# A change to a kernel

A Trainium2 kernel in Tile. Each change is traced through the code before it is run; then its result is given, and at the end why.

## The inputs

From the reference program:

~~~python
kernel_name = 'mk_adaln_d1_jaxref_r4_f4c4b8'
_drawn_inputs = setup_inputs
def setup_inputs(seed: int=0):
    np.random.seed(seed)
    _w = jnp.asarray
    def _L0_attn_setup():
        import jax, jax.numpy as jnp
        import numpy as np
        B, N, D_IN, D_OUT, H = (2, 512, 256, 256, 16)
        HEAD_DIM = D_OUT // H
        key = jax.random.key(seed)
        ks = jax.random.split(key, 8)
        s = 0.02
        return {'x': jax.random.normal(ks[0], (B, N, D_IN), dtype=jnp.float32), 'Wq': jax.random.normal(ks[1], (D_IN, D_OUT), dtype=jnp.float32) * s, 'Wk': jax.random.normal(ks[2], (D_IN, D_OUT), dtype=jnp.float32) * s, 'Wv': jax.random.normal(ks[3], (D_IN, D_OUT), dtype=jnp.float32) * s, 'Wo': jax.random.normal(ks[4], (D_OUT, D_OUT), dtype=jnp.float32) * s, 'bo': jnp.zeros((D_OUT,), dtype=jnp.float32), 'w': jax.random.uniform(ks[5], (H,), dtype=jnp.float32), 'v': jax.random.uniform(ks[6], (H,), dtype=jnp.float32)}
    _L0_attn_in = _L0_attn_setup()
    def _L0_ffn_setup():
        import jax, jax.numpy as jnp
        import numpy as np
        B, S, D = (4, 1024, 256)
        DD = 4 * D
        N_EXPERTS = 8
        CAPACITY = 1.0
        LN_EPS = 1e-05
        key = jax.random.key(seed)
        ks = jax.random.split(key, 8)
        s1 = 1.0 / np.sqrt(D)
        s2 = 1.0 / np.sqrt(DD)
        return {'x': jax.random.normal(ks[0], (B, S, D), jnp.float32), 'gate_w': jax.random.normal(ks[1], (N_EXPERTS, D), jnp.float32) * 0.02, 'ln_w': jnp.ones((D,), jnp.float32), 'ln_b': jnp.zeros((D,), jnp.float32), 'fc1s': jax.random.normal(ks[2], (N_EXPERTS, DD, D), jnp.float32) * s1, 'b1s': jax.random.normal(ks[3], (N_EXPERTS, DD), jnp.float32) * s1, 'fc2s': jax.random.normal(ks[4], (N_EXPERTS, D, DD), jnp.float32) * s2, 'b2s': jax.random.normal(ks[5], (N_EXPERTS, D), jnp.float32) * s2}
    _L0_ffn_in = _L0_ffn_setup()
    _L0_c = _w((lambda *s: np.random.randn(*s).astype(np.float32) * 0.05)(2, 256))
    _L0_wmod = _w((lambda *s: np.random.randn(*s).astype(np.float32) * 0.05)(256, 6 * 256) * 256 ** (-0.5))
    _d = {'L0_attn_x': _L0_attn_in['x'], 'L0_attn_Wq': _L0_attn_in['Wq'], 'L0_attn_Wk': _L0_attn_in['Wk'], 'L0_attn_Wv': _L0_attn_in['Wv'], 'L0_attn_Wo': _L0_attn_in['Wo'], 'L0_attn_bo': _L0_attn_in['bo'], 'L0_attn_w': _L0_attn_in['w'], 'L0_attn_v': _L0_attn_in['v'], 'L0_ffn_gate_w': _L0_ffn_in['gate_w'], 'L0_ffn_ln_w': _L0_ffn_in['ln_w'], 'L0_ffn_ln_b': _L0_ffn_in['ln_b'], 'L0_ffn_fc1s': _L0_ffn_in['fc1s'], 'L0_ffn_b1s': _L0_ffn_in['b1s'], 'L0_ffn_fc2s': _L0_ffn_in['fc2s'], 'L0_ffn_b2s': _L0_ffn_in['b2s'], 'L0_c': _L0_c, 'L0_wmod': _L0_wmod}
    _x0 = _d['L0_attn_x']
    _d['L0_attn_x'] = jax.random.normal(jax.random.fold_in(jax.random.key(seed), 1), (2, 2048, 256), dtype=_x0.dtype)
    del _x0
    return _d
def setup_inputs(seed=0):
    import zlib
    import numpy as np
    out = dict(_drawn_inputs(seed))
    spreads = {'L0_attn_bo': (0.0, 0.322), 'L0_ffn_ln_w': (1.0, 0.6), 'L0_ffn_ln_b': (0.0, 2.0)}
    factors = {'L0_attn_Wq': 8.0,
     'L0_attn_Wk': 8.0,
     'L0_attn_Wv': 8.0,
     'L0_attn_Wo': 8.0,
     'L0_attn_w': 8.0,
     'L0_attn_v': 8.0,
     'L0_ffn_b1s': 49.429,
     'L0_ffn_b2s': 64.0}
    for name, (base, spread) in spreads.items():
        noise = np.random.default_rng([zlib.crc32(name.encode()), seed]).standard_normal(out[name].shape)
        drawn = base * np.exp(spread * noise) if base else spread * noise
        out[name] = jnp.asarray(drawn.astype(out[name].dtype))
    for name, factor in factors.items():
        out[name] = (out[name] * factor).astype(out[name].dtype)
    return out
~~~

## The kernel

This version passes the check below. Parts that the changes do not touch are left out, as marked.

~~~python
from contextlib import ExitStack
import concourse.bass as bass
import concourse.tile as tile
from concourse import mybir
from concourse.bass import ds, ts
from concourse.masks import make_identity
from concourse._compat import with_exitstack
FP = mybir.dt.float32
BF = mybir.dt.bfloat16
HP = mybir.dt.float16
I32 = mybir.dt.int32
AF = mybir.ActivationFunctionType
ALU = mybir.AluOpType
AX = mybir.AxisListType
PSUM = bass.MemoryType.PSUM
DRAM = bass.MemoryType.DRAM
P = 128
B = 2
N = 2048
# ... lines 20 to 27 stand in the diff
DC = D // P
E = 8
DF = 4 * D
FC = DF // P
# ... lines 32 to 37 stand in the diff
FAR = 1024.0
def bcast_rows(row: bass.AP, n: int) -> bass.AP:
    return row.rearrange("(o d) -> o d", o=1).broadcast_to([n, row.shape[0]])
def backwards(t: bass.AP, first: int, n: int) -> bass.AP:
    return bass.AP(tensor=t.tensor, offset=t.offset + first, ap=[list(t.ap[0]), [-1, n]])
def col(v: bass.AP) -> bass.AP:
    return v.rearrange("(h o) -> h o", o=1)
@with_exitstack
def adaln_block_kernel(
    ctx: ExitStack,
    tc: tile.TileContext,
    x: bass.AP,
    wq: bass.AP,
    wk: bass.AP,
    wv: bass.AP,
    wo: bass.AP,
    bo: bass.AP,
    rw: bass.AP,
    rv: bass.AP,
    gate_wT: bass.AP,
    ln_w: bass.AP,
    ln_b: bass.AP,
    fc1T: bass.AP,
    b1T: bass.AP,
    fc2T: bass.AP,
    b2: bass.AP,
    cT: bass.AP,
    wmod: bass.AP,
    out: bass.AP,
):
    nc = tc.nc
    xr = x.rearrange("b n d -> (b n) d")
    outr = out.rearrange("b n d -> (b n) d")
    cst = ctx.enter_context(tc.tile_pool(name="cst", bufs=1))
# ... lines 72 to 81 stand in the diff
    nc.scalar.dma_start(out=lnw_sb, in_=ln_w.rearrange("(c p) -> p c", p=P))
    lnb_sb = cst.tile([P, DC], FP, name="lnb_sb")
    nc.scalar.dma_start(out=lnb_sb, in_=ln_b.rearrange("(c p) -> p c", p=P))
    modr = cst.tile([P, B, 4, D], FP, name="modr")
    modc = cst.tile([P, 2, DC, B], FP, name="modc")
    gabo = cst.tile([P, B, D], FP, name="gabo")
# ... lines 88 to 134 stand in the diff
                nc.tensor.matmul(
                    pc[:, m, :], lhsT=wm[:, k, ts(m, P)], rhs=cs[:, k, :],
                    start=(k == 0), stop=(k == DC - 1),
                )
        nc.vector.tensor_copy(modc[:, 0, :, :], pc[:, 0:DC, :])
        nc.vector.tensor_scalar(modc[:, 1, :, :], pc[:, DC : 2 * DC, :], 1.0, None, ALU.add)
        for b in range(B):
            csr = mp.tile([P, DC, P], FP, name=f"csr_{b}", tag="csr", bufs=2)
            for k in range(DC):
                nc.vector.tensor_scalar(csr[:, k, :], ones_f, cs[:, k, b : b + 1], None, ALU.mult)
            for half in range(2):
                pr = ps_m.tile([P, 512], FP, name=f"pr_{b}_{half}", tag="pr")
                for k in range(DC):
                    nc.tensor.matmul(
# ... lines 149 to 158 stand in the diff
                nc.vector.tensor_scalar(sgn, g, 0.0, 2.0, ALU.is_ge, ALU.mult)
# ... lines 160 to 384 stand in the diff
    wp = ctx.enter_context(tc.tile_pool(name="wp", bufs=2))
    fp = ctx.enter_context(tc.tile_pool(name="fp", bufs=2))
    ps_r = ctx.enter_context(tc.tile_pool(name="ps_r", bufs=2, space=PSUM))
    ps_t = ctx.enter_context(tc.tile_pool(name="ps_t", bufs=2, space=PSUM))
    ps_h = ctx.enter_context(tc.tile_pool(name="ps_h", bufs=2, space=PSUM))
    ps_o = ctx.enter_context(tc.tile_pool(name="ps_o", bufs=2, space=PSUM))
    def weights(e: int):
        w1 = wp.tile([P, DC, DF], FP, name=f"w1_{e}", tag="w1")
        nc.sync.dma_start(out=w1, in_=fc1T[e].rearrange("(c p) f -> p c f", p=P))
        w2 = wp.tile([P, FC, D], FP, name=f"w2_{e}", tag="w2")
        nc.sync.dma_start(out=w2, in_=fc2T[e].rearrange("(c p) d -> p c d", p=P))
        b2b = wp.tile([P, D], FP, name=f"b2b_{e}", tag="b2b")
        nc.sync.dma_start(out=b2b, in_=bcast_rows(b2[e], P))
        return w1, w2, b2b
    b1_sb = rt.tile([P, E * FC], FP, name="b1_sb")
    nc.sync.dma_start(out=b1_sb, in_=b1T)
    red = rt.tile([P, NT], FP, name="red")
    nc.vector.tensor_reduce(red, logits, AX.X, ALU.max)
    score = rt.tile([P, NT, E], FP, name="score")
    nc.vector.tensor_tensor(
        score, logits, red.rearrange("p (t o) -> p t o", o=1).broadcast_to([P, NT, E]), ALU.subtract
    )
    nc.scalar.activation(score, score, AF.Exp)
    nc.vector.tensor_reduce(red, score, AX.X, ALU.add)
    nc.vector.reciprocal(red, red)
    nc.vector.tensor_tensor(
        score, score, red.rearrange("p (t o) -> p t o", o=1).broadcast_to([P, NT, E]), ALU.mult
    )
    nc.sync.dma_start(
        out=z_d[:, D:ZW].rearrange("(t p) e -> p t e", p=P), in_=score
    )
    sc_e = rt.tile([P, E, NT], FP, name="sc_e")
    nc.vector.tensor_copy(sc_e, score.rearrange("p t e -> p e t"))
    thr = rt.tile([P, E], I32, name="thr0", tag="thr", bufs=2)
    nc.vector.memset(thr, 0)
    for bit in range(29, -1, -1):
        cand = small.tile([P, E], I32, name=f"cand_{bit}", tag="cand")
        nc.vector.tensor_scalar(cand, thr, 1 << bit, None, ALU.bitwise_or)
        ge = small.tile([P, E, NT], FP, name=f"ge_{bit}", tag="ge")
        nc.vector.tensor_tensor(
            ge,
            sc_e,
            cand.bitcast(FP).rearrange("p (e o) -> p e o", o=1).broadcast_to([P, E, NT]),
            ALU.is_ge,
        )
        cnt = small.tile([P, E], FP, name=f"cnt_{bit}", tag="cnt")
        nc.vector.tensor_reduce(cnt, ge, AX.X, ALU.add)
        pcnt = ps_r.tile([P, E], FP, name=f"pcnt_{bit}", tag="r")
        nc.tensor.matmul(pcnt, lhsT=ones_f, rhs=cnt, start=True, stop=True)
        inc = small.tile([P, E], I32, name=f"inc_{bit}", tag="inc")
        nc.vector.tensor_scalar(inc, pcnt, float(CAP), float(1 << bit), ALU.is_ge, ALU.mult)
        nthr = rt.tile([P, E], I32, name=f"thr_{bit}", tag="thr", bufs=2)
        nc.vector.tensor_tensor(nthr, thr, inc, ALU.bitwise_or)
        thr = nthr
    SEG = 2 * E
    strict = rt.tile([P, P], BF, name="strict")
    nc.gpsimd.memset(strict, 1.0)
    nc.gpsimd.affine_select(
        out=strict, in_=strict, pattern=[[1, P]], compare_op=ALU.is_gt, fill=0.0, base=0,
        channel_multiplier=-1,
    )
    ones_b = rt.tile([P, P], BF, name="ones_b")
    nc.vector.memset(ones_b, 1.0)
    seg = rt.tile([P, SEG, NT], FP, name="seg")
    nc.vector.memset(seg, 1.0)
    nc.vector.memset(seg[:, :, 0:1], 0.0)
    iota_s = rt.tile([P, CAP], HP, name="iota_s")
    nc.gpsimd.iota(
        iota_s, pattern=[[1, CAP]], base=0, channel_multiplier=0,
        allow_small_or_imprecise_dtypes=True,
    )
    tok = rt.tile([P, NT, 2], BF, name="tok")
    nc.gpsimd.iota(
        tok[:, :, 0], pattern=[[1, NT]], base=0, channel_multiplier=0,
        allow_small_or_imprecise_dtypes=True,
    )
    nc.gpsimd.iota(
        tok[:, :, 1], pattern=[[0, NT]], base=0, channel_multiplier=1,
        allow_small_or_imprecise_dtypes=True,
    )
    thr_b = thr.bitcast(FP).rearrange("p (e o) -> p e o", o=1).broadcast_to([P, E, NT])
    hit = rt.tile([P, 2, E, NT], BF, name="hit")
# ... lines 467 to 469 left out
    p_in = ps_r.tile([P, SEG * NT], FP, name="p_in", tag="r")
    nc.tensor.matmul(p_in, lhsT=strict, rhs=hit_f, start=True, stop=True)
    p_all = ps_r.tile([P, SEG * NT], FP, name="p_all", tag="r")
    nc.tensor.matmul(p_all, lhsT=ones_b, rhs=hit_f, start=True, stop=True)
    run = rt.tile([P, SEG, NT], FP, name="run")
    run_f = run.rearrange("p s t -> p (s t)")
    nc.vector.tensor_tensor_scan(
        run_f, seg.rearrange("p s t -> p (s t)"), p_all, 0.0, ALU.mult, ALU.add
    )
    above = rt.tile([P, E, 1], FP, name="above")
    nc.vector.tensor_copy(above, run[:, 0:E, NT - 1 : NT])
    pos = rt.tile([P, 2, E, NT], FP, name="pos")
    pos_f = pos.rearrange("p k e t -> p (k e t)")
    nc.vector.tensor_tensor(pos_f, run_f, p_all, ALU.subtract)
    nc.vector.tensor_tensor(pos_f, pos_f, p_in, ALU.add)
    nc.vector.tensor_tensor(pos[:, 1], pos[:, 1], above.broadcast_to([P, E, NT]), ALU.add)
    take = rt.tile([P, E, NT], FP, name="take")
# ... lines 487 to 489 left out
    slot = rt.tile([P, E, NT], FP, name="slot")
# ... lines 491 to 525 left out
    def expert(e: int, picked, w1, w2, b2b):
        idx, second, zs = picked
        yT = fp.tile([P, DC, CAP], FP, name=f"yT_{e}", tag="yT")
        for f in range(DC):
            tr = ps_t.tile([P, NS, P], FP, name=f"trf_{e}_{f}", tag="t")
# ... lines 531 to 536 left out
        hT = fp.tile([P, FC, CAP], FP, name=f"hT_{e}", tag="hT")
# ... lines 538 to 547 left out
        for s in range(NS):
# ... lines 549 to 552 left out
            gate = fp.tile([P, D], FP, name=f"gate_{e}_{s}", tag="gate")
# ... lines 554 to 557 left out
            po = ps_o.tile([P, D], FP, name=f"pof_{e}_{s}", tag="o")
            for f in range(FC):
                nc.tensor.matmul(
                    po, lhsT=hT[:, f, ts(s, P)], rhs=w2[:, f, :],
# ... lines 562 to 586 left out
def kernel(**inputs):
# ... lines 588 to 612 left out
    for name, a in laid.items():
        a = np.ascontiguousarray(a)
        arrays[f"in_{name}_dram"] = a
        args.append(
            nc.dram_tensor(f"in_{name}_dram", a.shape, mybir.dt.from_np(a.dtype), kind="ExternalInput").ap()
        )
    args.append(nc.dram_tensor("out_0_dram", (B, N, D), FP, kind="ExternalOutput").ap())
# ... lines 620 to 623 left out
~~~

## The check

Each version is built for the chip and then run in the instruction-level simulator with its race detector on. The run must end, and the outputs must be finite and agree with the reference within bounds. A version can fail by a data race, a semaphore race, a deadlock, NaN or inf, wrong values, a read of memory that it has not written, or a refusal by the build. The simulator fills memory that was never written with NaN and refuses most reads of bytes that still belong to an earlier tile. Tile gives a tile its slot at its first write; tiles of one tag take their slots in the order in which the code first writes them, while other ready work may be reordered; a deadlock over slots is found when the kernel is built. The race detector takes semaphore waits and drains, with what follows from them, as order. Queue order serves between TensorE's matmuls and transposes, except in the row-tile case below; on another engine it does not order a compute instruction's write after an earlier compute instruction's read, whatever the distance. It also counts as data races, when nothing orders them, two engines on one PSUM bank and 32-partition quadrant, reads included; two matmuls from different row tiles of one tiling mode into one bank and quadrant; and two Pool instructions in which different Q7 cores both read or both write the same 16 partitions, the cores being counted from each operand's start partition. A wait on an engine's compute instruction covers its earlier compute instructions. Most reads of SBUF or PSUM bytes last written under another tensor's name are refused, padding included.

## Change 1, to the kernel above

~~~diff
--- before.py
+++ after.py
@@ -20,8 +20,9 @@
 D = 256
 H = 16
 HD = D // H
-G = 4
-NG = H // G
+RG = 4
+HG = 2
+VW = HD + 1
 NQ = N // P
 NT = B * NQ
 NTOK = B * N
@@ -32,6 +33,8 @@
 CAP = NTOK // E
 NS = CAP // P
 EPS = 1e-5
+TR = 64
+TH = P // TR
 RW = N + P
 ZW = D + E
 MASKED = -3.0e38
@@ -72,10 +75,15 @@
     dram = ctx.enter_context(tc.tile_pool(name="dram", bufs=1, space=DRAM))
     rhat_d = dram.tile([H, RW], FP, name="rhat_d")
     z_d = dram.tile([NTOK, ZW], FP, name="z_d")
+    q_d = [[dram.tile([P, 512], FP, name=f"q_d_{b}_{i}") for i in range(HG * 4)] for b in range(B)]
+    k_d = [[dram.tile([P, 512], FP, name=f"k_d_{b}_{i}") for i in range(HG * 4)] for b in range(B)]
+    v_d = [[dram.tile([H, 512, VW], FP, name=f"v_d_{b}_{i}") for i in range(4)] for b in range(B)]
     ident = cst.tile([P, P], FP, name="ident")
     make_identity(nc, ident)
     ones_f = cst.tile([P, P], FP, name="ones_f")
     nc.vector.memset(ones_f, 1.0)
+    mhalf = cst.tile([P, 1], FP, name="mhalf")
+    nc.vector.memset(mhalf, -0.5)
     gw_sb = cst.tile([P, DC, E], FP, name="gw_sb")
     nc.scalar.dma_start(out=gw_sb, in_=gate_wT.rearrange("(c p) e -> p c e", p=P))
     lnw_sb = cst.tile([P, DC], FP, name="lnw_sb")
@@ -88,47 +96,69 @@
     logits = cst.tile([P, NT, E], FP, name="logits")
     actx = ctx.enter_context(ExitStack())
     aw = actx.enter_context(tc.tile_pool(name="aw", bufs=1))
-    wq_sb = aw.tile([P, DC, NG * P], FP, name="wq_sb")
-    wk_sb = aw.tile([P, DC, NG * P], FP, name="wk_sb")
-    wv_sb = aw.tile([P, DC, NG * P], FP, name="wv_sb")
-    wo_sb = aw.tile([P, B, NG, D], FP, name="wo_sb")
-    def rstd_of(dst: bass.AP, var: bass.AP):
-        nc.vector.tensor_scalar(dst, var, EPS, None, ALU.add)
-        nc.scalar.activation(dst, dst, AF.Sqrt)
-        nc.vector.reciprocal(dst, dst)
-    nc.scalar.dma_start(out=wq_sb, in_=wq.rearrange("(c p) f -> p c f", p=P))
-    nc.scalar.dma_start(out=wk_sb, in_=wk.rearrange("(c p) f -> p c f", p=P))
-    nc.scalar.dma_start(out=wv_sb, in_=wv.rearrange("(c p) f -> p c f", p=P))
-    mv1 = aw.tile([P, NT, 2], FP, name="mv1")
-    rs1 = aw.tile([P, NT], FP, name="rs1")
-    with tc.tile_pool(name="xs", bufs=3) as xs:
-        for c in range(NT // 4):
-            xt = xs.tile([P, 4, D], FP, name=f"xs_{c}", tag="xs")
-            nc.sync.dma_start(
-                out=xt, in_=xr[ds(c * 512, 512), :].rearrange("(c p) d -> p c d", p=P)
-            )
-            for k in range(4):
-                st = xs.tile([P, 6], FP, name=f"st1_{c}_{k}", tag="st")
-                nc.vector.bn_stats(st, xt[:, k, :])
-                nc.vector.bn_aggr(mv1[:, 4 * c + k, :], st)
-        rstd_of(rs1, mv1[:, :, 1])
+    wq_sb = aw.tile([P, DC, D], FP, name="wq_sb")
+    wk_sb = aw.tile([P, DC, D], FP, name="wk_sb")
+    wv_sb = aw.tile([P, DC, D], FP, name="wv_sb")
+    wo_sb = aw.tile([P, B, HG, D], FP, name="wo_sb")
+    for w, w_sb in ((wq, wq_sb), (wk, wk_sb), (wv, wv_sb)):
+        for c in range(DC):
+            nc.scalar.dma_start(
+                out=w_sb[:, c, :].rearrange("p (h f) -> p h f", f=HD),
+                in_=w[ts(c, P), :].rearrange("p (h f) -> p h f", f=32)[:, :, 0:HD],
+            )
     with tc.tile_pool(name="mod", bufs=1) as mp, tc.tile_pool(
         name="ps_m", bufs=2, space=PSUM
     ) as ps_m:
+        ct = mp.tile([P, DC, B], FP, name="ct")
+        nc.sync.dma_start(out=ct, in_=cT.rearrange("(c p) b -> p c b", p=P))
+        vw = mp.tile([P, 2], FP, name="vw")
+        for h in range(H):
+            for i, s in ((0, rv), (1, rw)):
+                nc.sync.dma_start(out=vw[ts(h, P // H), i : i + 1], in_=bcast_rows(s[h : h + 1], P // H))
         wm = mp.tile([P, DC, 6 * D], FP, name="wm")
         nc.sync.dma_start(out=wm, in_=wmod.rearrange("(c p) f -> p c f", p=P))
-        ct = mp.tile([P, DC, B], FP, name="ct")
-        nc.sync.dma_start(out=ct, in_=cT.rearrange("(c p) b -> p c b", p=P))
-        wor = mp.tile([P, NG, D], FP, name="wor")
-        nc.scalar.dma_start(out=wor, in_=wo.rearrange("(g p) f -> p g f", p=P))
+        wor = mp.tile([P, HG, D], FP, name="wor")
+        for h in range(H):
+            nc.scalar.dma_start(out=wor[ts(h % 8, HD), h // 8, :], in_=wo[ds(32 * h, HD), :])
         bob = mp.tile([P, D], FP, name="bob")
-        nc.sync.dma_start(out=bob, in_=bcast_rows(bo, P))
+        nc.scalar.dma_start(out=bob, in_=bcast_rows(bo, P))
         sg = mp.tile([P, DC, B], FP, name="sg")
         nc.scalar.activation(sg, ct, AF.Exp, scale=-1.0)
         nc.vector.tensor_scalar(sg, sg, 1.0, None, ALU.add)
         nc.vector.reciprocal(sg, sg)
         cs = mp.tile([P, DC, B], FP, name="cs")
         nc.vector.tensor_tensor(cs, ct, sg, ALU.mult)
+        RC = N * H // P
+        negw = mp.tile([P, 1], FP, name="negw")
+        nc.vector.tensor_scalar(negw, vw[:, 1:2], -1.0, None, ALU.mult)
+        ev = mp.tile([P, 1], FP, name="ev")
+        nc.scalar.activation(ev, vw[:, 0:1], AF.Exp)
+        nc.vector.tensor_scalar(ev, ev, 1.0, None, ALU.add)
+        row = mp.tile([P, 1], I32, name="row")
+        nc.gpsimd.iota(row, pattern=[[0, 1]], base=0, channel_multiplier=1)
+        nc.vector.tensor_scalar(row, row, P // H - 1, None, ALU.bitwise_and)
+        first = mp.tile([P, 1], FP, name="first")
+        nc.vector.tensor_copy(first, row)
+        nc.vector.tensor_scalar(first, first, float(RC), None, ALU.mult)
+        dist = mp.tile([P, RC], FP, name="dist")
+        nc.gpsimd.iota(
+            dist, pattern=[[1, RC]], base=0, channel_multiplier=0,
+            allow_small_or_imprecise_dtypes=True,
+        )
+        nc.vector.tensor_scalar(dist, dist, first, None, ALU.add)
+        rd = mp.tile([P, RC], FP, name="rd")
+        nc.scalar.activation(rd, dist, AF.Exp, bias=vw[:, 0:1], scale=negw)
+        nc.vector.tensor_scalar(rd, rd, 1.0, None, ALU.add)
+        nc.vector.reciprocal(rd, rd)
+        nc.vector.tensor_scalar(rd, rd, ev, 1.0 / float(HD) ** 0.5, ALU.mult, ALU.mult)
+        none = mp.tile([H, P - 1], FP, name="none")
+        nc.vector.memset(none, 0.0)
+        nc.sync.dma_start(out=rhat_d[:, 0 : P - 1], in_=none)
+        for h in range(H):
+            r = rhat_d[h, P - 1 : P - 1 + N]
+            nc.sync.dma_start(
+                out=r.rearrange("(c t) -> c t", t=RC), in_=rd[ts(h, P // H), :]
+            )
         pc = ps_m.tile([P, 2 * DC, B], FP, name="pc", tag="pc", bufs=1)
         for m in range(2 * DC):
             for k in range(DC):
@@ -149,10 +179,10 @@
                         pr, lhsT=csr[:, k, :], rhs=wm[:, k, ds(2 * D + half * 512, 512)],
                         start=(k == 0), stop=(k == DC - 1),
                     )
-                nc.vector.tensor_copy(
+                nc.scalar.copy(
                     modr[:, b, 2 * half : 2 * half + 2, :].rearrange("p s d -> p (s d)"), pr
                 )
-            nc.vector.tensor_scalar(modr[:, b, 2, :], modr[:, b, 2, :], 1.0, None, ALU.add)
+            nc.gpsimd.tensor_scalar(modr[:, b, 2, :], modr[:, b, 2, :], 1.0, None, ALU.add)
             for s in (0, 3):
                 g = modr[:, b, s, :]
                 sgn = mp.tile([P, D], FP, name=f"sgn_{b}_{s}", tag="sgn", bufs=2)
@@ -160,225 +190,410 @@
                 nc.vector.scalar_tensor_tensor(g, g, -1.0, g, ALU.mult, ALU.max)
                 nc.vector.tensor_scalar(g, g, 0.25, None, ALU.max)
                 nc.vector.scalar_tensor_tensor(g, sgn, 1.0, g, ALU.subtract, ALU.mult)
-            nc.vector.tensor_tensor(gabo[:, b, :], modr[:, b, 0, :], bob, ALU.mult)
-            for g in range(NG):
+            nc.gpsimd.tensor_tensor(gabo[:, b, :], modr[:, b, 0, :], bob, ALU.mult)
+            for g in range(HG):
                 nc.gpsimd.tensor_tensor(
                     wo_sb[:, b, g, :], wor[:, g, :], modr[:, b, 0, :], ALU.mult
                 )
-        vw = mp.tile([H, 2], FP, name="vw")
-        nc.sync.dma_start(out=vw[:, 0:1], in_=col(rv))
-        nc.sync.dma_start(out=vw[:, 1:2], in_=col(rw))
-        negw = mp.tile([H, 1], FP, name="negw")
-        nc.vector.tensor_scalar(negw, vw[:, 1:2], -1.0, None, ALU.mult)
-        ev = mp.tile([H, 1], FP, name="ev")
-        nc.scalar.activation(ev, vw[:, 0:1], AF.Exp)
-        nc.vector.tensor_scalar(ev, ev, 1.0, None, ALU.add)
-        dist = mp.tile([H, N], FP, name="dist")
-        nc.gpsimd.iota(
-            dist, pattern=[[1, N]], base=0, channel_multiplier=0,
-            allow_small_or_imprecise_dtypes=True,
-        )
-        rh = mp.tile([H, RW], FP, name="rh")
-        nc.vector.memset(rh, 0.0)
-        rd = rh[:, P - 1 : P - 1 + N]
-        nc.scalar.activation(rd, dist, AF.Exp, bias=vw[:, 0:1], scale=negw)
-        nc.vector.tensor_scalar(rd, rd, 1.0, None, ALU.add)
-        nc.vector.reciprocal(rd, rd)
-        nc.vector.tensor_scalar(
-            rd, rd, ev, 1.0 / float(HD) ** 0.5, ALU.mult, ALU.mult
-        )
-        nc.sync.dma_start(out=rhat_d, in_=rh)
     xin = actx.enter_context(tc.tile_pool(name="xin", bufs=2))
     stat = actx.enter_context(tc.tile_pool(name="stat", bufs=2))
-    hTp = actx.enter_context(tc.tile_pool(name="hTp", bufs=1))
-    qkv = actx.enter_context(tc.tile_pool(name="qkv", bufs=5))
-    tabp = actx.enter_context(tc.tile_pool(name="tabp", bufs=5))
-    sp = actx.enter_context(tc.tile_pool(name="sp", bufs=6))
-    ptp = actx.enter_context(tc.tile_pool(name="ptp", bufs=3))
-    x1p = actx.enter_context(tc.tile_pool(name="x1p", bufs=1))
+    hTp = actx.enter_context(tc.tile_pool(name="hTp", bufs=2))
+    ev_p = actx.enter_context(tc.tile_pool(name="ev_p", bufs=3))
+    krp = actx.enter_context(tc.tile_pool(name="krp", bufs=2))
+    qrp = actx.enter_context(tc.tile_pool(name="qrp", bufs=2))
+    vhp = actx.enter_context(tc.tile_pool(name="vhp", bufs=3))
+    tabp = actx.enter_context(tc.tile_pool(name="tabp", bufs=2))
+    sp = actx.enter_context(tc.tile_pool(name="sp", bufs=3))
+    PTB = 6
+    ptp = actx.enter_context(tc.tile_pool(name="ptp", bufs=PTB))
+    avp = actx.enter_context(tc.tile_pool(name="avp", bufs=2))
+    cxp = actx.enter_context(tc.tile_pool(name="cxp", bufs=1))
     ep = actx.enter_context(tc.tile_pool(name="ep", bufs=2))
-    ps_sc = actx.enter_context(tc.tile_pool(name="ps_sc", bufs=4, space=PSUM))
+    ps_sc = actx.enter_context(tc.tile_pool(name="ps_sc", bufs=1, space=PSUM))
     ps_tr = actx.enter_context(tc.tile_pool(name="ps_tr", bufs=2, space=PSUM))
-    ps_av = actx.enter_context(tc.tile_pool(name="ps_av", bufs=1, space=PSUM))
-    ps_po = actx.enter_context(tc.tile_pool(name="ps_po", bufs=1, space=PSUM))
-    def ln1_apply(b: int):
-        hT = hTp.tile([P, DC, N], FP, name=f"hT_{b}", tag="hT")
-        for c in range(NQ // 4):
-            trs = [
-                ps_tr.tile([P, 4, P], FP, name=f"tr1_{b}_{c}_{f}", tag="tr") for f in range(DC)
-            ]
+    ps_av = actx.enter_context(tc.tile_pool(name="ps_av", bufs=2, space=PSUM))
+    def rstd_of(dst: bass.AP, var: bass.AP, name: str):
+        v = stat.tile(list(dst.shape), FP, name=f"rv_{name}", tag="rv")
+        t = stat.tile(list(dst.shape), FP, name=f"rt_{name}", tag="rt")
+        r = stat.tile(list(dst.shape), FP, name=f"rr_{name}", tag="rr")
+        nc.gpsimd.tensor_scalar(v, var, EPS, None, ALU.add)
+        nc.gpsimd.tensor_tensor(r, v, mhalf.broadcast_to(list(dst.shape)), ALU.pow)
+        nc.gpsimd.tensor_tensor(t, r, r, ALU.mult)
+        nc.gpsimd.tensor_tensor(t, t, v, ALU.mult)
+        nc.gpsimd.tensor_scalar(t, t, -0.5, 1.5, ALU.mult, ALU.add)
+        nc.gpsimd.tensor_tensor(dst, r, t, ALU.mult)
+    def prologue(b: int, c: int):
+        u = f"{b}_{c}"
+        s = {}
+        def load():
+            s["x"] = xin.tile([P, 4, D], FP, name=f"xt_{u}", tag="xt")
+            nc.sync.dma_start(
+                out=s["x"], in_=xr[ds(b * N + c * 512, 512), :].rearrange("(k p) d -> p k d", p=P)
+            )
+        def stats():
+            s["mv"] = stat.tile([P, 4, 2], FP, name=f"mv1_{u}", tag="mv1")
+            s["rs"] = stat.tile([P, 4], FP, name=f"rs1_{u}", tag="rs1")
             for k in range(4):
-                t = b * NQ + 4 * c + k
-                xt = xin.tile([P, D], FP, name=f"xt_{t}", tag="xt", bufs=4)
-                nc.sync.dma_start(out=xt, in_=xr[ts(t, P), :])
+                st = stat.tile([P, 6], FP, name=f"st1_{u}_{k}", tag="st")
+                nc.vector.bn_stats(st, s["x"][:, k, :])
+                nc.vector.bn_aggr(s["mv"][:, k, :], st)
+            rstd_of(s["rs"], s["mv"][:, :, 1], f"1_{u}")
+        def apply():
+            for k in range(4):
                 nc.vector.tensor_scalar(
-                    xt, xt, mv1[:, t, 0:1], rs1[:, t : t + 1], ALU.subtract, ALU.mult
-                )
-                for f in range(DC):
-                    nc.tensor.transpose(trs[f][:, k, :], xt[:, ts(f, P)], ident)
-            for f in range(DC):
-                nc.vector.tensor_scalar(
-                    hT[:, f, ts(c, 512)],
-                    trs[f].rearrange("p c t -> p (c t)"),
-                    modc[:, 1, f, b : b + 1],
-                    modc[:, 0, f, b : b + 1],
-                    ALU.mult,
-                    ALU.add,
-                )
-        return hT
-    def project(b: int, g: int, hT):
-        qs, ks, vs = [], [], []
-        for c in range(N // 512):
-            for w_sb, tag, dst in ((wq_sb, "q", qs), (wk_sb, "k", ks)):
-                pp = ps_sc.tile([P, 512], FP, name=f"p{tag}_{b}_{g}_{c}", tag="sc")
+                    s["x"][:, k, :], s["x"][:, k, :], s["mv"][:, k, 0:1], s["rs"][:, k : k + 1],
+                    ALU.subtract, ALU.mult,
+                )
+            s["hT"] = hTp.tile([P, DC, 512], FP, name=f"hT_{u}", tag="hT")
+        def turn(f: int):
+            tr = ps_tr.tile([P, 4, P], FP, name=f"tr1_{u}_{f}", tag="tr")
+            for k in range(4):
+                nc.tensor.transpose(tr[:, k, :], s["x"][:, k, ts(f, P)], ident)
+            nc.scalar.activation(
+                s["hT"][:, f, :], tr.rearrange("p c t -> p (c t)"), AF.Identity,
+                bias=modc[:, 0, f, b : b + 1], scale=modc[:, 1, f, b : b + 1],
+            )
+        def qk(g: int, w_sb, dst, tag: str):
+            pp = ps_tr.tile([P, 512], FP, name=f"p{tag}_{u}_{g}", tag="tr")
+            for k in range(DC):
+                nc.tensor.matmul(
+                    pp, lhsT=w_sb[:, k, ts(g, P)], rhs=s["hT"][:, k, :],
+                    start=(k == 0), stop=(k == DC - 1),
+                )
+            t = ev_p.tile([P, 512], FP, name=f"{tag}_{u}_{g}", tag="qk", bufs=2)
+            nc.scalar.copy(t, pp)
+            nc.sync.dma_start(out=dst[b][g * 4 + c], in_=t)
+        def val(k2: int):
+            pv = ps_tr.tile([P, 2, D], FP, name=f"pv_{u}_{k2}", tag="tr")
+            for i in range(2):
                 for k in range(DC):
                     nc.tensor.matmul(
-                        pp, lhsT=w_sb[:, k, ts(g, P)], rhs=hT[:, k, ts(c, 512)],
+                        pv[:, i, :], lhsT=s["hT"][:, k, ts(2 * k2 + i, P)], rhs=wv_sb[:, k, :],
                         start=(k == 0), stop=(k == DC - 1),
                     )
-                t = qkv.tile([P, 512], FP, name=f"{tag}_{b}_{g}_{c}", tag=tag)
-                nc.scalar.copy(t, pp)
-                dst.append(t)
-            pv = ps_sc.tile([P, 4, P], FP, name=f"pv_{b}_{g}_{c}", tag="sc")
-            for k4 in range(4):
-                for k in range(DC):
-                    nc.tensor.matmul(
-                        pv[:, k4, :],
-                        lhsT=hT[:, k, ts(4 * c + k4, P)],
-                        rhs=wv_sb[:, k, ts(g, P)],
-                        start=(k == 0), stop=(k == DC - 1),
-                    )
-            vt = qkv.tile([P, 4, P], FP, name=f"v_{b}_{g}_{c}", tag="v")
-            nc.scalar.copy(vt, pv)
-            vs.append(vt)
-        return qs, ks, vs
-    def table(b: int, h: int):
+            vt = ev_p.tile([P, 2, H, VW], FP, name=f"vt_{u}_{k2}", tag="vt", bufs=2)
+            nc.gpsimd.memset(vt[:, :, :, HD:VW], 1.0)
+            nc.scalar.copy(vt[:, :, :, 0:HD], pv.rearrange("p k (h f) -> p k h f", f=HD))
+            for i in range(2):
+                nc.sync.dma_start(
+                    out=v_d[b][c][:, ts(2 * k2 + i, P), :].rearrange("h p f -> p h f"),
+                    in_=vt[:, i, :, :],
+                )
+        work = [load, stats, apply]
+        work += [lambda f=f: turn(f) for f in range(DC)]
+        for g in range(HG):
+            work.append(lambda g=g: qk(g, wq_sb, q_d, "q"))
+            work.append(lambda g=g: qk(g, wk_sb, k_d, "k"))
+        work += [lambda k2=k2: val(k2) for k2 in range(2)]
+        return work
+    def head_inputs(b: int, h: int):
+        g, i = h // 8, h % 8
+        kr = krp.tile([P, N], FP, name=f"kr_{b}_{h}", tag="kr")
+        qr = qrp.tile([P, N], FP, name=f"qr_{b}_{h}", tag="qr")
+        for c in range(4):
+            for r in range(RG):
+                nc.sync.dma_start(
+                    out=kr[ds(32 * r, HD), ts(c, 512)], in_=k_d[b][g * 4 + c][ts(i, HD), :]
+                )
+                nc.sync.dma_start(
+                    out=qr[ds(32 * r, HD), ts(c, 512)], in_=q_d[b][g * 4 + c][ts(i, HD), :]
+                )
         tb = tabp.tile([P, N], FP, name=f"tb_{b}_{h}", tag="tab")
-        r = rhat_d[h, :]
-        src = bass.AP(tensor=r.tensor, offset=r.offset, ap=[[1, P], [1, N]])
-        nc.sync.dma_start(out=tb, in_=src)
-        return tb
-    def attend(b: int, g: int, q: int, qs, ks, vs, tabs, x1):
-        n = (q + 1) * P
-        u = f"{b}_{g}_{q}"
-        ss = [sp.tile([P, N], FP, name=f"s_{u}_{j}", tag="s") for j in range(G)]
-        nm = stat.tile([P, G], FP, name=f"nm_{u}", tag="nm", bufs=3)
-        sm = stat.tile([P, G], FP, name=f"sm_{u}", tag="sm", bufs=3)
-        for c in range((n + 511) // 512):
-            w = min(512, n - 512 * c)
-            for j in range(G):
-                sc = ps_sc.tile([P, 512], FP, name=f"sc_{u}_{j}_{c}", tag="sc")
+        row = rhat_d[h, :]
+        nc.sync.dma_start(
+            out=tb, in_=bass.AP(tensor=row.tensor, offset=row.offset, ap=[[1, P], [1, N]])
+        )
+        vh = vhp.tile([P, NQ * VW + 16], FP, name=f"vh_{b}_{h}", tag="vh")
+        nc.gpsimd.memset(vh[:, NQ * VW :], 0.0)
+        for c in range(4):
+            nc.sync.dma_start(
+                out=vh[:, ds(4 * c * VW, 4 * VW)].rearrange("p (k f) -> p k f", f=VW),
+                in_=v_d[b][c][h].rearrange("(k p) f -> p k f", p=P),
+            )
+        return kr, qr, tb, vh
+    def epilogue(b: int, g: int, cx, last: bool):
+        u = f"{b}_{g}"
+        s = {}
+        _, sb, cb1, gb = (modr[:, b, i, :] for i in range(4))
+        tt = nc.vector.tensor_tensor if last else nc.gpsimd.tensor_tensor
+        def load():
+            s["x1"] = ep.tile([P, 4, D], FP, name=f"x1_{u}", tag="x1")
+            nc.sync.dma_start(
+                out=s["x1"], in_=xr[ds(b * N + g * 512, 512), :].rearrange("(k p) d -> p k d", p=P)
+            )
+            for k in range(4):
+                nc.gpsimd.tensor_tensor(s["x1"][:, k, :], s["x1"][:, k, :], gabo[:, b, :], ALU.add)
+            s["mv2"] = stat.tile([P, 4, 2], FP, name=f"mv2_{u}", tag="mv2")
+            s["mv3"] = stat.tile([P, 4, 2], FP, name=f"mv3_{u}", tag="mv3")
+            s["rs2"] = stat.tile([P, 4], FP, name=f"rs2_{u}", tag="rs2")
+            s["rs3"] = stat.tile([P, 4], FP, name=f"rs3_{u}", tag="rs3")
+            s["h2"] = ep.tile([P, 4, D], FP, name=f"h2_{u}", tag="h2", bufs=1)
+        def turn(k: int):
+            tr = ps_tr.tile([P, HG, P], FP, name=f"trc_{u}_{k}", tag="tr")
+            for f in range(HG):
+                nc.tensor.transpose(tr[:, f, :], cx[:, 4 * g + k, ts(f, P)], ident)
+            s["cT"] = ep.tile([P, HG, P], FP, name=f"cT_{u}_{k}", tag="cT")
+            nc.scalar.copy(s["cT"], tr)
+        def project(k: int):
+            po = ps_tr.tile([P, D], FP, name=f"po_{u}_{k}", tag="tr")
+            for f in range(HG):
                 nc.tensor.matmul(
-                    sc[:, :w],
-                    lhsT=qs[q // 4][32 * j : 32 * j + HD, ts(q % 4, P)],
-                    rhs=ks[c][32 * j : 32 * j + HD, :w],
-                    start=True, stop=True,
-                )
-                nc.vector.scalar_tensor_tensor(
-                    ss[j][:, ds(512 * c, w)], sc[:, :w], 0.0,
-                    backwards(tabs[j], n - 1 - 512 * c, w), ALU.max, ALU.mult,
-                )
-        for j in range(G):
-            s = ss[j]
-            nc.vector.tensor_reduce(nm[:, j : j + 1], s[:, :n], AX.X, ALU.max, negate=True)
-            nc.gpsimd.affine_select(
-                out=s[:, ts(q, P)], in_=s[:, ts(q, P)], pattern=[[-1, P]],
-                compare_op=ALU.is_ge, fill=MASKED, base=0, channel_multiplier=1,
-            )
-            nc.scalar.activation(
-                s[:, :n], s[:, :n], AF.Exp, bias=nm[:, j : j + 1], accum_out=sm[:, j : j + 1]
-            )
-        av = ps_av.tile([P, P], FP, name=f"av_{u}", tag="av")
-        for j in range(G):
-            for k0 in range(0, q + 1, 4):
-                kn = min(4, q + 1 - k0)
-                tr = ps_tr.tile([P, 4, P], FP, name=f"tr_{u}_{j}_{k0}", tag="tr")
-                for k in range(kn):
-                    nc.tensor.transpose(tr[:, k, :], ss[j][:, ts(k0 + k, P)], ident)
-                pt = ptp.tile([P, 4, P], FP, name=f"pt_{u}_{j}_{k0}", tag="pt")
-                nc.scalar.copy(pt[:, :kn, :], tr[:, :kn, :])
-                for k in range(kn):
-                    nc.tensor.matmul(
-                        av[ts(j, 32), :],
-                        lhsT=vs[k0 // 4][:, k, ts(j, 32)],
-                        rhs=pt[:, k, :],
-                        start=(k0 + k == 0), stop=(k0 + k == q),
-                    )
-        rc = stat.tile([P, G], FP, name=f"rc_{u}", tag="rc", bufs=3)
-        nc.vector.reciprocal(rc, sm)
-        rx = ep.tile([P, G, 32], FP, name=f"rx_{u}", tag="rx")
-        nc.gpsimd.tensor_copy(
-            rx, rc.rearrange("p (j o) -> p j o", o=1).broadcast_to([P, G, 32])
-        )
-        trr = ps_tr.tile([P, 4, P], FP, name=f"trr_{u}", tag="tr")
-        nc.tensor.transpose(trr[:, 0, :], rx.rearrange("p j o -> p (j o)"), ident)
-        rT = ep.tile([P, P], FP, name=f"rT_{u}", tag="rT")
-        nc.scalar.copy(rT, trr[:, 0, :])
-        cT_sb = ep.tile([P, P], FP, name=f"cT_{u}", tag="cTu")
-        nc.vector.tensor_tensor(cT_sb, av, rT, ALU.mult)
-        po = ps_po.tile([P, D], FP, name=f"po_{u}", tag="po")
-        nc.tensor.matmul(po, lhsT=cT_sb, rhs=wo_sb[:, b, g, :], start=True, stop=True)
-        nc.vector.tensor_tensor(x1[:, q, :], po, x1[:, q, :], ALU.add)
-    def epilogue(b: int, x1, mv):
-        _, sb, cb1, gb = (modr[:, b, s, :] for s in range(4))
-        rs = stat.tile([P, NQ], FP, name=f"rs2_{b}", tag="rs2")
-        rstd_of(rs, mv[:, :, 1])
-        halves = [
-            sp.tile([P, NQ // 2, D], FP, name=f"h2_{b}_{i}", tag="s") for i in range(2)
-        ]
-        h2s = [halves[t // (NQ // 2)][:, t % (NQ // 2), :] for t in range(NQ)]
-        mv3 = stat.tile([P, NQ, 2], FP, name=f"mv3_{b}", tag="mv3")
-        pg = ps_av.tile([P, NQ, E], FP, name=f"pg_{b}", tag="av")
-        for t in range(NQ):
-            h2 = h2s[t]
+                    po, lhsT=s["cT"][:, f, :], rhs=wo_sb[:, b, f, :],
+                    start=(f == 0), stop=(f == HG - 1),
+                )
+            x1 = s["x1"][:, k, :]
+            nc.vector.tensor_tensor(x1, po, x1, ALU.add)
+            st = stat.tile([P, 6], FP, name=f"st2_{u}_{k}", tag="st")
+            nc.vector.bn_stats(st, x1)
+            nc.vector.bn_aggr(s["mv2"][:, k, :], st)
+            if k == 3:
+                rstd_of(s["rs2"], s["mv2"][:, :, 1], f"2_{u}")
+        def modulate(k: int):
+            x1, h2 = s["x1"][:, k, :], s["h2"][:, k, :]
             nc.vector.tensor_scalar(
-                h2, x1[:, t, :], mv[:, t, 0:1], rs[:, t : t + 1], ALU.subtract, ALU.mult
-            )
-            nc.vector.tensor_tensor(h2, h2, cb1, ALU.mult)
-            nc.vector.tensor_tensor(h2, h2, sb, ALU.add)
-            base = ep.tile([P, D], FP, name=f"base_{b}_{t}", tag="row", bufs=4)
+                h2, x1, s["mv2"][:, k, 0:1], s["rs2"][:, k : k + 1], ALU.subtract, ALU.mult
+            )
+            tt(h2, h2, cb1, ALU.mult)
+            tt(h2, h2, sb, ALU.add)
+            base = ep.tile([P, D], FP, name=f"base_{u}_{k}", tag="row", bufs=3)
             nc.gpsimd.tensor_tensor(base, h2, gb, ALU.mult)
-            nc.gpsimd.tensor_tensor(base, base, x1[:, t, :], ALU.add)
-            nc.sync.dma_start(out=outr[ds(b * N + t * P, P), :], in_=base)
-            st = stat.tile([P, 6], FP, name=f"st3_{b}_{t}", tag="st")
+            nc.gpsimd.tensor_tensor(base, base, x1, ALU.add)
+            nc.sync.dma_start(out=outr[ds(b * N + (4 * g + k) * P, P), :], in_=base)
+        def score(k: int):
+            h2 = s["h2"][:, k, :]
+            st = stat.tile([P, 6], FP, name=f"st3_{u}_{k}", tag="st")
             nc.vector.bn_stats(st, h2)
-            nc.vector.bn_aggr(mv3[:, t, :], st)
-            tr = ps_tr.tile([P, 4, P], FP, name=f"trg_{b}_{t}", tag="tr")
+            nc.vector.bn_aggr(s["mv3"][:, k, :], st)
+            tr = ps_tr.tile([P, DC, P], FP, name=f"trg_{u}_{k}", tag="tr")
             for f in range(DC):
                 nc.tensor.transpose(tr[:, f, :], h2[:, ts(f, P)], ident)
-            hT2 = ep.tile([P, DC, P], FP, name=f"hT2_{b}_{t}", tag="hT2")
-            nc.scalar.copy(hT2, tr[:, :DC, :])
+            s["hT2"] = ep.tile([P, DC, P], FP, name=f"hT2_{u}_{k}", tag="cT")
+            nc.scalar.copy(s["hT2"], tr)
+        def gate(k: int):
+            pg = ps_tr.tile([P, E], FP, name=f"pg_{u}_{k}", tag="tr")
             for f in range(DC):
                 nc.tensor.matmul(
-                    pg[:, t, :], lhsT=hT2[:, f, :], rhs=gw_sb[:, f, :],
+                    pg, lhsT=s["hT2"][:, f, :], rhs=gw_sb[:, f, :],
                     start=(f == 0), stop=(f == DC - 1),
                 )
-        nc.vector.tensor_copy(logits[:, ts(b, NQ), :], pg)
-        rs3 = stat.tile([P, NQ], FP, name=f"rs3_{b}", tag="rs3")
-        rstd_of(rs3, mv3[:, :, 1])
-        for t in range(NQ):
-            z = ep.tile([P, D], FP, name=f"z_{b}_{t}", tag="row", bufs=4)
+            nc.scalar.copy(logits[:, b * NQ + 4 * g + k, :], pg)
+            if k == 3:
+                rstd_of(s["rs3"], s["mv3"][:, :, 1], f"3_{u}")
+        def rows(k: int):
+            z = ep.tile([P, D], FP, name=f"z_{u}_{k}", tag="row", bufs=3)
             nc.vector.tensor_scalar(
-                z, h2s[t], mv3[:, t, 0:1], rs3[:, t : t + 1], ALU.subtract, ALU.mult
-            )
-            nc.sync.dma_start(out=z_d[ds(b * N + t * P, P), 0:D], in_=z)
-    for b in range(B):
-        hT = ln1_apply(b)
-        x1 = x1p.tile([P, NQ, D], FP, name=f"x1_{b}", tag="x1")
-        nc.sync.dma_start(out=x1, in_=x[b].rearrange("(t p) d -> p t d", p=P))
-        for t in range(NQ):
-            nc.gpsimd.tensor_tensor(x1[:, t, :], x1[:, t, :], gabo[:, b, :], ALU.add)
-        mv = stat.tile([P, NQ, 2], FP, name=f"mv2_{b}", tag="mv2")
-        for g in range(NG):
-            qs, ks, vs = project(b, g, hT)
-            tabs = [table(b, G * g + j) for j in range(G)]
-            for q in range(NQ):
-                attend(b, g, q, qs, ks, vs, tabs, x1)
-                if g == NG - 1:
-                    st = stat.tile([P, 6], FP, name=f"st2_{b}_{q}", tag="st")
-                    nc.vector.bn_stats(st, x1[:, q, :])
-                    nc.vector.bn_aggr(mv[:, q, :], st)
-        epilogue(b, x1, mv)
+                z, s["h2"][:, k, :], s["mv3"][:, k, 0:1], s["rs3"][:, k : k + 1],
+                ALU.subtract, ALU.mult,
+            )
+            nc.sync.dma_start(out=z_d[ds(b * N + (4 * g + k) * P, P), 0:D], in_=z)
+        work = [load]
+        for k in range(4):
+            work += [lambda k=k: turn(k), lambda k=k: project(k)]
+        work += [lambda k=k: modulate(k) for k in range(4)]
+        for k in range(4):
+            work += [lambda k=k: score(k), lambda k=k: gate(k)]
+        work += [lambda k=k: rows(k) for k in range(4)]
+        return work
+    PACKS = [[0, 1, 2, 3], [4, 5], [6, 7]] + [[q] for q in range(8, NQ)]
+    units = [(b, h, qs) for b in range(B) for h in range(H) for qs in PACKS]
+    TB = 4 * TH
+    inputs = {}
+    ctxs = {}
+    groups = {}
+    sums = {}
+    queues = [[] for _ in range(RG)]
+    order = []
+    live = []
+    rounds = []
+    closing = []
+    fillers = []
+    def scores(i: int):
+        b, h, qs = units[i]
+        kr, qr, tb, _ = inputs[b, h]
+        sc = ps_sc.tile([P, RG, 512], FP, name=f"sc_{i}", tag="sc")
+        s = sp.tile([P, N], FP, name=f"s_{i}", tag="s")
+        m = stat.tile([P, 4], FP, name=f"m_{i}", tag="m", bufs=3)
+        at, spans = 0, []
+        for q in qs:
+            w = P * (q + 1) // RG
+            for r in range(RG):
+                nc.tensor.matmul(
+                    sc[:, r, ds(at, w)],
+                    lhsT=qr[ds(32 * r, HD), ts(q, P)],
+                    rhs=kr[ds(32 * r, HD), ts(r, w)],
+                    start=True, stop=True,
+                )
+            spans.append((q, at, w))
+            at += w
+        for j, (q, at, w) in enumerate(spans):
+            n = RG * w
+            rev = bass.AP(
+                tensor=tb.tensor, offset=tb.offset + n - 1, ap=[list(tb.ap[0]), [-w, RG], [-1, w]]
+            )
+            nc.vector.tensor_tensor_reduce(
+                out=s[:, ds(RG * at, n)].rearrange("p (r w) -> p r w", w=w),
+                in0=sc[:, :, ds(at, w)], in1=rev, scale=1.0, scalar=0.0,
+                op0=ALU.mult, op1=ALU.max, accum_out=m[:, j : j + 1],
+            )
+        for j, (q, at, w) in enumerate(spans):
+            n = RG * w
+            nc.vector.tensor_scalar(
+                s[:, ds(RG * at, n)], s[:, ds(RG * at, n)], 0.0, m[:, j : j + 1],
+                ALU.max, ALU.subtract,
+            )
+            diag = s[:, ds(RG * at + n - P, P)]
+            nc.gpsimd.affine_select(
+                out=diag, in_=diag, pattern=[[-1, P]],
+                compare_op=ALU.is_ge, fill=MASKED, base=0, channel_multiplier=1,
+            )
+        blocks = [(q, kt) for q in qs for kt in range(q + 1)]
+        pt = {}
+        for k0 in range(0, len(blocks), TB):
+            rounds.append((i, s, pt, blocks, k0, min(TB, len(blocks) - k0)))
+    def turn_round():
+        i, s, pt, blocks, k0, kn = rounds.pop(0)
+        b, h, qs = units[i]
+        if k0 == 0:
+            while len(live) >= PTB - 1:
+                products(4)
+            pt["t"] = ptp.tile([P, 16, P], FP, name=f"pt_{i}", tag="pt")
+            pt["left"] = len(blocks)
+            live.append(pt)
+        trs = [
+            ps_tr.tile([P, TB, TR], FP, name=f"tr_{i}_{k0}_{a}", tag="tr") for a in range(TH)
+        ]
+        for k in range(kn):
+            for a in range(TH):
+                nc.tensor.transpose(
+                    trs[a][:, k, :], s[ts(a, TR), ts(k0 + k, P)], ident[ts(a, TR), ts(a, TR)]
+                )
+        for a in range(TH):
+            nc.scalar.activation(
+                pt["t"][:, ds(k0, kn), ts(a, TR)], trs[a][:, :kn, :], AF.Exp
+            )
+        for k in range(k0, k0 + kn):
+            q, kt = blocks[k]
+            g = q // 4
+            if (b, h, g) not in groups:
+                groups[b, h, g] = dict(left=sum(4 * g + j + 1 for j in range(4)), id=(b, h, g))
+                order.append(groups[b, h, g])
+            j = q % 4 if h % 2 == 0 else 3 - q % 4
+            queues[j].append((groups[b, h, g], q, kt, pt, k))
+    def products(n: int, full: bool = False):
+        done = 0
+        while done < n:
+            ok = [j for j in range(RG) if queues[j] and queues[j][0][0] in order[:2]]
+            if not ok or (full and len(ok) < RG):
+                break
+            for j in ok:
+                grp, q, kt, pt, k = queues[j].pop(0)
+                b, h, g = grp["id"]
+                if "av" not in grp:
+                    grp["av"] = ps_av.tile([P, P], FP, name=f"av_{b}_{h}_{g}", tag="av")
+                vh = inputs[b, h][3]
+                nc.tensor.matmul(
+                    grp["av"][ds(32 * j, 32), :],
+                    lhsT=vh[:, ds(kt * VW, 32)], rhs=pt["t"][:, k, :],
+                    start=(kt == 0), stop=(kt == q),
+                )
+                done += 1
+                pt["left"] -= 1
+                if pt["left"] == 0:
+                    live.remove(pt)
+                grp["left"] -= 1
+                if grp["left"] == 0:
+                    order.remove(grp)
+                    grp["sb"] = avp.tile([P, P], FP, name=f"avs_{b}_{h}_{g}", tag="avs", bufs=3)
+                    nc.scalar.copy(grp["sb"], grp["av"])
+                    closing.append([grp, 0])
+        return done
+    def close_groups():
+        for c in list(closing):
+            grp, stage = c
+            b, h, g = grp["id"]
+            u = f"{b}_{h}_{g}"
+            if stage == 0:
+                tr = ps_tr.tile([P, RG, 32], FP, name=f"trs_{u}", tag="tr")
+                nc.tensor.transpose(tr.rearrange("p j f -> p (j f)"), grp["sb"], ident)
+                if (b, h) not in sums:
+                    sums[b, h] = [avp.tile([P, NQ, VW], FP, name=f"cs_{b}_{h}", tag="cs"), 0]
+                nc.scalar.copy(sums[b, h][0][:, ts(g, 4), :], tr[:, :, 0:VW])
+                sums[b, h][1] += 1
+            else:
+                closing.remove(c)
+                if sums[b, h][1] < 4 and h < H - 1:
+                    continue
+                if h == 0:
+                    ctxs[b] = cxp.tile([P, NQ, D], FP, name=f"ctx_{b}", tag="ctx")
+                gs = [g] if h == H - 1 else range(4)
+                cs = sums[b, h][0]
+                if h < H - 1:
+                    if sums[b, h][1] > 4:
+                        continue
+                    sums[b, h][1] = 5
+                rc = avp.tile([P, NQ], FP, name=f"rc_{u}", tag="rc")
+                g0, gn = gs[0], len(gs)
+                nc.vector.reciprocal(
+                    rc[:, 0 : 4 * gn].rearrange("p (q o) -> p q o", o=1),
+                    cs[:, ds(4 * g0, 4 * gn), HD:VW],
+                )
+                o = ctxs[b][:, ds(4 * g0, 4 * gn), ts(h, HD)].rearrange("p (g j) f -> p g j f", j=4)
+                if h % 2:
+                    o = bass.AP(
+                        tensor=o.tensor, offset=o.offset + 3 * D,
+                        ap=[list(o.ap[0]), list(o.ap[1]), [-D, 4], list(o.ap[3])],
+                    )
+                nc.vector.tensor_tensor(
+                    o, cs[:, ds(4 * g0, 4 * gn), 0:HD].rearrange("p (g j) f -> p g j f", j=4),
+                    rc[:, 0 : 4 * gn].rearrange("p (g j o) -> p g j o", j=4, o=1)
+                    .broadcast_to([P, gn, 4, HD]),
+                    ALU.mult,
+                )
+                if h == H - 1:
+                    fillers.extend(epilogue(b, g, ctxs[b], b == B - 1))
+                continue
+            c[1] += 1
+    ENG = mybir.EngineType
+    with tc.manual_schedule(engines={ENG.PE, ENG.DVE, ENG.Activation, ENG.Pool}):
+        ahead = [prologue(0, c) for c in range(4)]
+        for w in ahead[0][:1] + ahead[1][:1]:
+            w()
+        for c in range(4):
+            if c + 2 < 4:
+                pass
+            for w in ahead[c][1 if c < 2 else 0 :]:
+                w()
+        for c in range(4):
+            fillers.extend(prologue(1, c))
+        inputs[0, 0] = head_inputs(0, 0)
+        inputs[0, 1] = head_inputs(0, 1)
+        i = 0
+        while i < len(units) or rounds or any(queues) or closing or fillers:
+            held = len(rounds)
+            if i < len(units):
+                b, h, qs = units[i]
+                scores(i)
+                nb = sum(q + 1 for q in qs)
+                if qs == [4, 5]:
+                    nh = b * H + h + 1
+                    if 1 < nh < B * H:
+                        inputs[divmod(nh, H)] = head_inputs(*divmod(nh, H))
+            else:
+                nb = 16
+            close_groups()
+            new = len(rounds) - held
+            n_old = held // 2 if i < len(units) else held
+            n_now = held - (len([r for r in rounds[:held] if r[0] == i - 1]) // 2) if i < len(units) else held
+            first = min(1, n_now)
+            for k in range(n_now):
+                turn_round()
+                products(-(-nb // max(1, n_now)), full=i < len(units))
+            if n_now == 0:
+                products(nb, full=i < len(units))
+            for _ in range(1 if i < len(units) else 4):
+                if fillers:
+                    fillers.pop(0)()
+            i += 1
     actx.close()
     rt = ctx.enter_context(tc.tile_pool(name="rt", bufs=1))
     small = ctx.enter_context(tc.tile_pool(name="small", bufs=2))
~~~

### Trace

1. Hunks in order.
- Constants: `G`, `NG` give way to `RG=4`, `HG=2`, `VW=17`; `TR=64`, `TH=2` are added.
- DRAM tiles `q_d`, `k_d`, `v_d` and the SBUF constant `mhalf` are new.
- Weights are loaded compact ([P,2,256]) by strided DMA; `vw`, `rd`, `dist` use 128 partitions; `rhat_d` is written in pieces.
- The `modr` copy moves to ScalarE; the +1 add and `gabo` move to Pool.
- Attention is rewritten: new pools, `ps_sc` bufs=1, `ps_tr` 2, `ps_av` 2, `rstd_of` on Pool, row-tiled scores, 64-row transposes, column-tiled products, all inside `tc.manual_schedule`.

2. Weights and table. `w[...]` viewed with `f=32`, `[:, :, 0:HD]`, matches the old width `NG*P=512` = 16 heads × 32; `wo[ds(32*h, HD), :]` follows that padding. `RC = 2048*16/128 = 256`; partition p holds head p//8 and distances (p&7)*256 onward. `rhat_d` columns 0..126 come from `none`, 127..2174 from `rd`; column 2175 is now unwritten. The `tb` read `[[1,P],[1,N]]` reaches at most 127+2047 = 2174, so it stays on written bytes.

3. PSUM. `sc` [P,4,512] fp32 is 4 banks; `tr` takes 2×1 bank (`[P,8,64]` fp32 = 2 KiB); `av` takes 2×1. Total 8 of 8. The `mod` pools are closed by then.

4. SBUF per partition, KiB. cst: `modr` 8, `gabo` 2, `logits` 1, others about 1.3, giving 12.3. aw: 2×3+4 = 10. xin 8, hTp 8, ev_p 4+4.25, krp 16, qrp 16, tabp 16, vhp 3×1.125 = 3.4, sp 24, ptp 6×8 = 48, avp 1.5+2.2+0.2, cxp 16, ep 8+4+2+3 = 17, stat about 1. Sum about 208: close, so bytes follow.
cst: 512+512+4(32)+64+32+32+8192+32+2048+1024 = 12,480. aw 10,240. xin 8,192. hTp 8,192. ev_p 4,096+4,352. kr/qr/tb 49,152. vhp 3,456. sp 24,576. ptp 49,152. avp 1,536+2,176+128. cxp 16,384. ep 8,192+4,096+2,048+3,072 = 17,408. stat: eleven small tags, at most 32 B a slot, 23 slots, 736.
Running: 12,480; 22,720; 39,104; 47,552; 96,704; 100,160; 124,736; 173,888; 177,728; 194,112; 211,520; 212,256. The Trainium skill, SBUF — State Buffer, puts usable space near 208 KiB = 212,992 B. The margin is a few hundred bytes; it fits unless padding is coarser or the carveout larger.

5. Score matmuls. `lhsT=qr[ds(32*r,16)]` uses row tile r and writes `sc[:, r, ...]`, bank r: each row tile has its own bank. Pack [0..3]: w = 32,64,96,128, `at` ends at 320. [4,5]: 352. [6,7]: 480. q=15: 512. All ≤512, each with start=True. Only rows 32r..32r+15 of `kr` and `qr` are loaded, and only those are read.

6. Distance. `rev` element (r,t) is column n−1−(rw+t) = n−1−key. Row p reads `rhat[p+n−1−key]`, which is distance index p+n−1−key−127 = qP+p−key. Future keys get the zeros. `m` = max(0, products); `max(s,0)−m` equals the old `max(sc,0)*table` minus its maximum, since the table is ≥0. The diagonal block is then masked and Exp runs after the transpose: exp(−3e38)=0.

7. Half transposes: do two row tiles meet in one bank? `trs[a]` are two live tiles, a=0 reading rows 0..63, a=1 rows 64..127, each in its own slot. `ps_tr` has two slots. Round k takes both; the next round likely takes them again in the same order if an even count of `tr` tiles comes between. After an odd count (one filler, one `close_groups` transpose), row tile 0 lands in the bank last used by row tile 1 or by a full-tile user. That slot is released only after the ScalarE Exp that read it, which waited on the earlier transposes; the new write waits on that release. The chain of waits orders them. Both `trs` are written and read within the round, so no third slot is held.

8. Products. Output `av[ds(32j,32)]` is quadrant j; the Trainium skill, PSUM — Partial Sum Buffer, states groups in different quadrants of a bank are independent. Each q of a group has its own j, with start at kt=0. `vh[ds(kt*17,32)]` for kt=15 ends at 287 < 288; the tail is memset. Row 16 sums the ones column. All four quadrants are written before `grp["sb"]` is copied. Odd heads: `o.offset+3*D` with step −D maps slot j to q=4g+3−j; `o.ap[2]` stepped by D inside one partition row, so this holds.

9. Slots. `av` is limited by `order[:2]` to 2. `pt`: `live` ≤4 before allocation, 6 slots. Could `while len(live) >= 5: products(4)` spin? Live tiles have queued blocks; queue heads follow group order, so the oldest group's queued blocks are reachable; with five tiles live, the oldest group's units (at most four) are all turned. It progresses.
`s`, 3 slots: at iteration i all rounds are turned except half of unit i−1's; s_{i−3} was finished at iteration i−1. Free.
`kr`, bufs 2: head h+1 loads at unit [4,5] of head h, after head h−1's scores. `vh`, 3 slots: head h−2's products are long done.

10. Batch crossing. 11 units a head, one filler an iteration. Batch 1's prologue is 4×11 = 44 items, done by iteration 44; `head_inputs(1,0)` comes at iteration 166. Batch 0's epilogues are 4×25 = 100 items. `turn(3)` of g=3, the last `cx` reader, is item about 83, near iteration 168+83 = 251 or later. `ctxs[1]` (bufs=1) is first written when head 0 of batch 1 closes all four groups, near iteration 190. So the VectorE write into `ctx_1` is written in code before the TensorE `turn` reads of `ctx_0`.

11. Is that a cycle? `ctx_1` needs the only `ctx` slot, released after `turn` and its transposes. If the manual schedule holds each engine in code order, VectorE stops at that `tensor_tensor`. The next `scores` needs `sc` (bufs=1), released by VectorE `tensor_tensor_reduce` queued behind; TensorE stops there, ahead of the later `turn` transposes. That closes the cycle. If ready work could be reordered: the later `turn` needs `tr` slots in tag order behind all rounds to iteration 251; those rounds feed groups needing `avs`, then `cs` (bufs 2). `cs_1_0` is freed only by the blocked write; `cs_1_1` takes the other slot and also waits on `ctx_1`; `cs_1_2`, near iteration 200, gets none. Its ScalarE copy holds a `trs_` tile; the next close holds the second. No `tr` slot remains for later `turn` calls. The count check: group 0 of head 15 closes near iteration 168, g=1 near 170, g=2 near 174, g=3 near 179; the queue runs one an iteration from 168, so by 190 only about 22 items have run, all of g=0. Groups 1–3 still have to read `ctx_0`.

12. Remaining places. `ALU.pow` on Pool and a three-dimensional `tensor_tensor_reduce` are new operands; the Trainium skill does not say whether either is refused. Early prologue: `xt` for c=2 follows both loads' readers; no cycle.

13. Weighing. Values, banks and initial writes hold. SBUF is tight but fits by the sum. The `ctx` slot cycle of steps 10–11 stands under either ordering and ranks above the possible refusals. The forecast is a deadlock over the single `ctx` slot, found at build.

Verdict before the run: it deadlocks (chance of passing: 8 in 100).

### Result

The version deadlocked.

~~~text
DeadlockException: Deadlock detected!
Tile x1_0_3_18502 (needed by I-18503, InstDMACopy from kernel.py::321) is waiting for a slot of tag 'x1' of pool 'ep' (bufs=2); all of that tag's slots are held by x1_0_1_14714, x1_0_2_16663.
Tile kr_1_3_14840 (needed by I-14842, InstDMACopy from kernel.py::295) is waiting for a slot of tag 'kr' of pool 'krp' (bufs=2); all of that tag's slots are held by kr_1_1_13182, kr_1_2_14020.
Tile qr_1_3_14841 (needed by I-14843, InstDMACopy from kernel.py::298) is waiting for a slot of tag 'qr' of pool 'qrp' (bufs=2); all of that tag's slots are held by qr_1_1_13183, qr_1_2_14021.
Tile tb_1_3_14874 (needed by I-14875, InstDMACopy from kernel.py::303) is waiting for a slot of tag 'tab' of pool 'tabp' (bufs=2); all of that tag's slots are held by tb_1_1_13216, tb_1_2_14054.
Tile ctx_1_14469 (needed by I-14472, InstTensorTensor from kernel.py::546) is waiting for a slot of tag 'ctx' of pool 'cxp' (bufs=1); all of that tag's slots are held by ctx_0_2035.
Tile sc_196_14588 (needed by I-14591, InstMatmult from kernel.py::420) is waiting for a slot of tag 'sc' of pool 'ps_sc' (bufs=1); all of that tag's slots are held by sc_195_14521.
If the tiles on a line above must be live at the same time, raise bufs= for their tag or give some of them another tag.
  line 835, in kernel: with tile.TileContext(nc) as tc:
~~~

## Trying a fix

Steps 10 and 11 found it: `ctx_1_14469` waits for the one `ctx` slot, held by `ctx_0_2035`; `sc_196_14588` and `x1_0_3_18502` are stuck in that cycle. A repair must trace batch 0's remaining `turn` reads before that write; step 4's margin of a few hundred bytes excludes a second slot.

~~~diff
--- before.py
+++ after.py
@@ -525,4 +525,6 @@
                     continue
                 if h == 0:
+                    while b > 0 and fillers:
+                        fillers.pop(0)()
                     ctxs[b] = cxp.tile([P, NQ, D], FP, name=f"ctx_{b}", tag="ctx")
                 gs = [g] if h == H - 1 else range(4)
~~~

Groups finish in order, so all four batch 0 epilogues are queued when head 0 of batch 1 closes. Draining them there puts every read of `ctx_0` ahead of the `ctx_1` write in each engine's code order. `tr`, `x1`, `h2` and `row` slots still turn over in sequence, and no space is added. The remaining risk is a race or wrong value in the rewritten attention that the failed build hid. Chance of passing: 71 in 100.

The patched version passed the check.

The run confirms that the drain breaks the cycle and that the failed build hid no second fault that the check sees; it was not on a chip. The patch cures the fault for the check, without another slot. It gives up the spreading of these items over the iterations: the remaining fillers are issued in one go, including 17 items after the last `ctx_0` read. "A repair must trace" is too strong: by the slot rule a second slot would also serve if other pools gave up 16 KiB.

## Why change 1 failed

The rule comes from the check and the message: a tile takes its slot at its first write and waits while all slots of its tag are held. So, with one slot, every read of the old tile has to be able to run before the first write of the next; a read that stands in code after that write, on an engine that the blocked write holds up, cannot. The old kernel kept no context tile for later reads: `attend` used each context at once, as `cT_sb`, in the matmul with `wo_sb`.

On a chip. The build stops while the instructions are being ordered, so no program exists and nothing reaches a chip.

The trace in hindsight. The forecast was right. Steps 10–11 decided it, and step 11's first branch (VectorE blocked, `sc` held) matches the message.

False steps:
- Steps 10–11, the iterations 168, 190 and 251 were estimates and run a few too early. By the numbers in the tile names, `ctx_1_14469` comes just before `sc_195_14521`, so the blocked write lies near iteration 194. `x1_0_1_14714` comes after `sc_196_14588`, so group 0's 25 items began near iteration 171 or later and the last `turn` lies near 253 or later. The order of write and read is unchanged.
- Step 11, "The next `scores` needs `sc`": the next one, `sc_195`, still got the slot; the one after it, `sc_196`, is the one that waits.
- Step 7, "only after the ScalarE Exp that read it": this holds for a slot that a round used. A full-tile user's slot is released after that tile's own ScalarE or VectorE reader. The chain of waits is the same.
- Step 9, "all rounds are turned except half of unit i−1's": unit i's own rounds, just appended by `scores(i)`, are left as well. `s_{i−3}` is still finished at iteration i−1.

Step 11 left the ordering under `manual_schedule` open and argued both cases. Step 12's doubt is settled for the check: the patched version keeps `ALU.pow` on Pool and the three-dimensional `tensor_tensor_reduce`, and it builds and passes. It also keeps every tile size, so the tight sum of step 4 does fit.

To carry over. When a change defers a tile's readers into a work queue, compare the code position of the last deferred read with the first write of the next tile of that tag that finds all its slots held. If the write comes first, all slots of the tag are held at it and the reads cannot run without it, either the tag needs another slot or those reads, with what they wait for, have to move ahead of that write, for instance by draining the queue up to the last of them.
